# A change to a kernel

A Trainium2 kernel in Tile. Each change is traced through the code before it is run; then its result is given, and at the end why.

## The inputs

From the reference program:

~~~python
kernel_name = 'mk_seq_preln_d2_jaxref_r8_3889a9'
~~~

The reference program's inputs, by name, type and shape:

~~~text
L0_attn_x: float32 [4, 512, 256]
L0_attn_w_project: float32 [768, 256]
L0_attn_w_out: float32 [256, 256]
L0_ffn_router_w: float32 [2048, 256]
L0_ffn_router_b: float32 [2048]
L0_ffn_expert_w: float32 [8, 256, 256]
L0_ffn_expert_b: float32 [8, 256]
L1_attn_w_qkv: float32 [3072, 256]
L1_attn_w_proj: float32 [256, 2048]
L1_ffn_gate_W_packed: int32 [2048, 128]
L1_ffn_gate_scales: float32 [2048, 8]
L1_ffn_up_W_packed: int32 [2048, 128]
L1_ffn_up_scales: float32 [2048, 8]
L1_ffn_down_W_packed: int32 [256, 1024]
L1_ffn_down_scales: float32 [256, 64]
~~~

## The kernel

This version passes the check below. Parts that the changes do not touch are left out, as marked.

~~~python
from contextlib import ExitStack
import concourse.bass as bass
import concourse.tile as tile
from concourse import mybir
from concourse._compat import with_exitstack
from concourse.masks import make_identity
F32 = mybir.dt.float32
BF16 = mybir.dt.bfloat16
I32 = mybir.dt.int32
AF = mybir.ActivationFunctionType
ALU = mybir.AluOpType
AX = mybir.AxisListType
PSUM = bass.MemoryType.PSUM
P = 128
HID = 256
NS, NB = 4, 512
NT = 16
NC = 4
NBLK = 4
EPS = 1e-5
NEG = -1.0e30
NH0 = 16
NE = 8
NKV, HPK = 4, 4
# ... lines 25 to 27 left out
def tile_transformer(
# ... lines 29 to 35 left out
    expert_w: bass.AP,
    w_qkv: bass.AP,
    w_proj: bass.AP,
    gate_w: bass.AP,
    gate_s: bass.AP,
    up_w: bass.AP,
    up_s: bass.AP,
    down_w: bass.AP,
    down_s: bass.AP,
    out: bass.AP,
):
# ... lines 47 to 62 stand in the diff
    )
    fold8 = const.tile([P, 8], F32, name="fold8")
    nc.vector.tensor_reduce(
        fold8, ident.rearrange("p (t b) -> p b t", b=8), AX.X, ALU.add
# ... lines 67 to 78 stand in the diff
        rs = small.tile([P, 4], F32, tag="ln_rs", name=f"ln_rs{j}")
        xn = pool.tile([P, 4, HID], F32, tag="xn", name=f"xn{j}")
        for t in range(4):
            nc.vector.bn_stats(st[:, t, :], xres[:, 4 * j + t, :])
            nc.vector.bn_aggr(mv[:, t, :], st[:, t, :])
        nc.scalar.activation(rs, mv[:, :, 1], AF.Sqrt, bias=eps_t)
        nc.vector.reciprocal(rs, rs)
        for t in range(4):
            src, dst = xres[:, 4 * j + t, :], xn[:, t, :]
            if deinterleave:
                src = src.rearrange("p (k two) -> p two k", two=2)
                dst = dst.rearrange("p (two k) -> p two k", two=2)
            nc.vector.tensor_scalar(
                dst, src, mv[:, t, 0:1], rs[:, t : t + 1], ALU.subtract, ALU.mult
            )
        return xn
    def transposed(xn, hc, ps_pool, tag, name):
        ps = ps_pool.tile([P, 4, P], F32, tag=tag, name=name)
        for t in range(4):
            nc.tensor.transpose(ps[:, t, :], xn[:, t, hc * P : (hc + 1) * P], ident)
        return ps
    def normed_T(j, pool, small, ps_pool, tag, deinterleave=False, out_pool=None):
        xn = layernorm(j, pool, small, deinterleave)
        xT = (out_pool or pool).tile([P, 2, 512], F32, tag="xT", name=f"xT{j}")
        for hc in range(2):
            ps = transposed(xn, hc, ps_pool, tag, f"xT_ps{j}_{hc}")
            nc.scalar.copy(xT[:, hc, :], ps.rearrange("p t q -> p (t q)"))
# ... lines 106 to 159 stand in the diff
        nc.gpsimd.memset(later, 0.0)
        nc.gpsimd.affine_select(
# ... lines 162 to 390 stand in the diff
        sc = pool.tile(shape, F32, tag="dq_s", name=f"dq_s{n}")
        nc.sync.dma_start(out=wi, in_=packed)
        for b in range(8):
            nc.sync.dma_start(out=sc[16 * b : 16 * b + 16], in_=scales(b))
        for half, dst in enumerate((low, high)):
            mi = pool.tile(shape, I32, tag="dq_m", name=f"dq_m{n}_{half}")
            si = pool.tile(shape, I32, tag="dq_i", name=f"dq_i{n}_{half}")
            a = pool.tile(shape, F32, tag="dq_a", name=f"dq_a{n}_{half}")
            b_ = pool.tile(shape, F32, tag="dq_b", name=f"dq_b{n}_{half}")
            if half:
# ... lines 401 to 423 left out
    with ExitStack() as l1:
        wb = l1.enter_context(tc.tile_pool(name="w_l1", bufs=1))
        wqkv = wb.tile([P, 2, NKV, HPK + 2, P], F32, name="wqkv")
        for hc in range(2):
            nc.sync.dma_start(out=wqkv[:, hc], in_=w_qkv[hc * P : (hc + 1) * P])
        wpj = wb.tile([P, NKV * HPK, HID], F32, name="wpj")
        nc.sync.dma_start(out=wpj, in_=w_proj.rearrange("(e p) h -> p e h", p=P))
        c1 = l1.enter_context(tc.tile_pool(name="l1_1", bufs=1))
# ... lines 432 to 519 stand in the diff
            xT = normed_T(j, c1, c1, ps_mm, "mm")
            v = c1.tile([P, 4, NKV, P], F32, tag="v", name=f"v{j}")
            for t in range(4):
                ps = ps_mm.tile([P, 512], F32, tag="mm", name=f"v1_ps{j}_{t}")
                for hc in range(2):
                    nc.tensor.matmul(
                        ps, lhsT=xT[:, hc, t * P : (t + 1) * P], rhs=wqkv[:, hc, :, HPK + 1, :],
                        start=hc == 0, stop=hc == 1,
                    )
                nc.scalar.copy(v[:, t].rearrange("p k d -> p (k d)"), ps)
            state[j] = xT, v, []
        def probs(j, kv):
            xT, _, _ = state[j]
            n = f"{j}_{kv}"
            qT = c1.tile([P, HPK, 512], F32, tag="qT", name=f"qT{n}")
            kT = c1.tile([P, 512], F32, tag="kT", name=f"kT1_{n}")
            for h in range(HPK + 1):
                ps = ps_mm.tile([P, 512], F32, tag="mm", name=f"qk1_ps{n}_{h}")
# ... lines 538 to 543 left out
            ps = ps_mm.tile([P, 4, HPK, 32], F32, tag="mm", name=f"s_{n}")
            for t in range(4):
                for c in range(NC):
                    at = t * P + 32 * c
# ... lines 548 to 556 left out
            sc = c2.tile([P, 16, 4], F32, tag="sc", name=f"sc{n}")
# ... lines 558 to 561 left out
            mx = c2.tile([P, 16], F32, tag="mx", name=f"mx1_{n}")
# ... lines 563 to 576 left out
        def mix(j, kv, pr):
            _, v, ys = state[j]
            if not kv:
                for i in range(2):
                    ys.append(ps_y.tile([P, 2, HID], F32, tag=f"y{i}", name=f"o1_{j}_{i}"))
# ... lines 582 to 592 left out
            avs = [
                ps_mm.tile([P, 4, HPK, 32], F32, tag="mm", name=f"a_{n}_{c}") for c in range(NC)
# ... lines 595 to 602 left out
            oq = oT.rearrange("p h (t c q) -> p c t h q", c=NC, q=32)
            for c in range(NC):
                nc.scalar.copy(oq[:, c], avs[c])
            last = kv == NKV - 1
            for t in range(4):
# ... lines 608 to 614 left out
                if last and t % 2:
                    both = xres[:, 4 * j + t - 1 : 4 * j + t + 1, :]
                    nc.vector.tensor_tensor(both, both, ys[t // 2], ALU.add)
        pending = None
        def attention_part(j, kv):
            nonlocal pending
            if kv == 0:
                if pending is not None:
                    mix(*pending)
                    pending = None
                start_block(j)
            pr = probs(j, kv)
# ... lines 627 to 649 stand in the diff
        d3 = f1.enter_context(tc.tile_pool(name="f1_3", bufs=3))
        ps_gu = f1.enter_context(tc.tile_pool(name="f1_gu", bufs=2, space=PSUM))
        ps_x = f1.enter_context(tc.tile_pool(name="f1_x", bufs=2, space=PSUM))
        ps_o = f1.enter_context(tc.tile_pool(name="f1_o", bufs=2, space=PSUM))
        wd = wd_p.tile([P, NJ, 2, HID], F32, name="wd")
        def inner(j):
            xT = normed_T(j, d2, d2, ps_x, "x", deinterleave=True)
            it = d2.tile([P, NJ, 2, 512], F32, tag="it", name=f"it{j}")
            for jj in range(NJ):
# ... lines 659 to 664 left out
                for par in range(2):
# ... lines 666 to 675 left out
                    th = d3.tile([P, 512], F32, tag="th", name=f"th_{n}")
# ... lines 677 to 680 left out
                    nc.vector.scalar_tensor_tensor(th, th, 1.0, gp, ALU.add, ALU.mult)
                    nc.vector.scalar_tensor_tensor(
                        it[:, jj, par, :], th, 0.5, up, ALU.mult, ALU.mult
                    )
            return it
        def down(j, it):
            for t in range(4):
                ps = ps_o.tile([P, HID], F32, tag="o", name=f"y_{j}_{t}")
                for c in range(2 * NJ):
                    nc.tensor.matmul(
                        ps, lhsT=it[:, c // 2, c % 2, t * P : (t + 1) * P],
# ... lines 692 to 700 stand in the diff
            if pending is not None:
                down(*pending)
            pending = (j, it)
        down(*pending)
def kernel(**inputs):
    import numpy as np
    import concourse.bacc as bacc
    from concourse.bass_utils import run_bass_kernel_spmd
    a = {k: np.asarray(v) for k, v in inputs.items()}
    def inner_units(m):
# ... lines 711 to 717 stand in the diff
        "bias": np.concatenate(
            [
                a["L0_ffn_router_b"].reshape(HID, NE).T.reshape(4, 512),
                a["L0_ffn_expert_b"].reshape(4, 512),
            ]
        ),
        "expert_w": a["L0_ffn_expert_w"].transpose(2, 0, 1),
        "w_qkv": a["L1_attn_w_qkv"].T.reshape(HID, NKV, HPK + 2, P),
        "w_proj": a["L1_attn_w_proj"].T,
        "gate_w": inner_units(a["L1_ffn_gate_W_packed"].T),
        "gate_s": inner_units(a["L1_ffn_gate_scales"].T).reshape(8, 2048),
        "up_w": inner_units(a["L1_ffn_up_W_packed"].T),
        "up_s": inner_units(a["L1_ffn_up_scales"].T).reshape(8, 2048),
        "down_w": a["L1_ffn_down_W_packed"].T.reshape(NJ, P, HID),
        "down_s": a["L1_ffn_down_scales"].T.reshape(NJ, 8, HID),
    }
    nc = bacc.Bacc("TRN2", target_bir_lowering=False, num_devices=1)
    arrays, args = {}, []
    for name, m in laid.items():
        m = np.ascontiguousarray(m)
        arrays[f"in_{name}"] = m
        args.append(
            nc.dram_tensor(
# ... lines 741 to 748 stand in the diff
~~~

## The check

Each version is built for the chip and then run in the instruction-level simulator with its race detector on. The run must end, and the outputs must be finite and agree with the reference within bounds. A version can fail by a data race, a semaphore race, a deadlock, NaN or inf, wrong values, a read of memory that it has not written, or a refusal by the build. The simulator fills memory that was never written with NaN and refuses most reads of bytes that still belong to an earlier tile. Tile gives a tile its slot at its first write; tiles of one tag take their slots in the order in which the code first writes them, while other ready work may be reordered; a deadlock over slots is found when the kernel is built. The race detector takes semaphore waits and drains, with what follows from them, as order. Queue order serves between TensorE's matmuls and transposes, except in the row-tile case below; on another engine it does not order a compute instruction's write after an earlier compute instruction's read, whatever the distance. It also counts as data races, when nothing orders them, two engines on one PSUM bank and 32-partition quadrant, reads included; two matmuls from different row tiles of one tiling mode into one bank and quadrant; and two Pool instructions in which different Q7 cores both read or both write the same 16 partitions, the cores being counted from each operand's start partition. A wait on an engine's compute instruction covers its earlier compute instructions. Most reads of SBUF or PSUM bytes last written under another tensor's name are refused, padding included.

## Change 1, to the kernel above

~~~diff
--- before.py
+++ after.py
@@ -47,16 +47,17 @@
     nc = tc.nc
     const = ctx.enter_context(tc.tile_pool(name="const", bufs=1))
     xres = const.tile([P, NT, HID], F32, name="xres")
-    def x_rows(dram, s, c, j):
-        rows = dram[s, j * P : (j + 1) * P, :].rearrange("(t c b) h -> c b t h", c=NC, b=8)
-        return rows[c]
-    def x_band(s, c, j):
-        at = 32 * c + 8 * s
-        return xres[at : at + 8, 4 * j : 4 * j + 4, :]
+    def load_x(j):
+        nc.sync.dma_start(
+            out=xres[:, 4 * j : 4 * j + 4, :], in_=x[:, 4 * j : 4 * j + 4, :]
+        )
+    load_x(0)
     ident = const.tile([P, P], F32, name="ident")
     make_identity(nc, ident)
     eps_t = const.tile([P, 1], F32, name="eps_t")
     nc.vector.memset(eps_t, EPS)
+    half_t = const.tile([P, 1], F32, name="half_t")
+    nc.vector.memset(half_t, 0.5)
     mask32 = const.tile([P, 32], F32, name="mask32")
     nc.vector.tensor_reduce(
         mask32, ident.rearrange("p (t b) -> p b t", b=32), AX.X, ALU.add
@@ -67,12 +68,16 @@
     )
     mask8 = const.tile([P, NS, 8], F32, name="mask8")
     nc.vector.tensor_copy(mask8, fold8.unsqueeze(1).to_broadcast([P, NS, 8]))
+    dn = ctx.enter_context(ExitStack())
+    ps_dn = dn.enter_context(tc.tile_pool(name="dn", bufs=2, space=PSUM))
     w_ffn0 = ctx.enter_context(ExitStack())
     wa = w_ffn0.enter_context(tc.tile_pool(name="w_ffn0", bufs=1, side="right"))
     rw = wa.tile([P, 2, NE, HID], F32, name="rw")
     ew = wa.tile([P, 2, NE, HID], F32, name="ew")
     bp = wa.tile([P, 512], BF16, name="bp")
     sel = wa.tile([P, 8, P], BF16, name="sel")
+    b1 = w_ffn0.enter_context(tc.tile_pool(name="f0_1", bufs=1, side="right"))
+    b2 = w_ffn0.enter_context(tc.tile_pool(name="f0_2", bufs=2, side="right"))
     def layernorm(j, pool, small, deinterleave=False):
         st = small.tile([P, 4, 6], F32, tag="ln_st", name=f"ln_st{j}")
         mv = small.tile([P, 4, 2], F32, tag="ln_mv", name=f"ln_mv{j}")
@@ -106,54 +111,131 @@
         return xT
     def add_residual(g, ps):
         nc.vector.tensor_tensor(xres[:, g, :], xres[:, g, :], ps, ALU.add)
+    xTs = {}
+    def dense(ps, g, w, pair, bias_at):
+        nc.tensor.matmul(
+            ps, lhsT=sel[:, bias_at + pair, :], rhs=bp, start=True, stop=False
+        )
+        xT = xTs[g // 4]
+        for hc in range(2):
+            nc.tensor.matmul(
+                ps, lhsT=xT[:, hc, (g % 4) * P : (g % 4 + 1) * P],
+                rhs=w[:, hc, 2 * pair : 2 * pair + 2, :].rearrange("p e o -> p (e o)"),
+                start=False, stop=hc == 1,
+            )
+    blocks_done = []
+    logits = {}
+    def router_pair(g, pair):
+        if not pair:
+            if g % 4 == 0:
+                assert g // 4 in blocks_done
+                xTs[g // 4] = normed_T(g // 4, b1, b2, ps_dn, "dn", out_pool=b2)
+            logits[g] = b2.tile([P, NE, HID], F32, tag="lg", name=f"lg{g}")
+        ps = ps_dn.tile([P, 512], F32, tag="dn", name=f"lg_ps{g}_{pair}")
+        dense(ps, g, rw, pair, 0)
+        nc.scalar.copy(
+            logits[g][:, 2 * pair : 2 * pair + 2, :].rearrange("p e o -> p (e o)"), ps
+        )
+    def top2(g):
+        d = logits.pop(g)
+        tt, stt = nc.vector.tensor_tensor, nc.vector.scalar_tensor_tensor
+        hi4 = b1.tile([P, 4, HID], F32, tag="hi4", name=f"hi4_{g}")
+        lo4 = b1.tile([P, 4, HID], F32, tag="lo4", name=f"lo4_{g}")
+        m2 = b1.tile([P, HID], F32, tag="m2", name=f"m2_{g}")
+        gap = b1.tile([P, HID], F32, tag="gap", name=f"gap_{g}")
+        th = b1.tile([P, HID], F32, tag="th", name=f"th_{g}")
+        w1 = b1.tile([P, HID], F32, tag="w1", name=f"w1_{g}")
+        c1 = b2.tile([P, NE], F32, tag="c1", name=f"c1_{g}")
+        c2 = b2.tile([P, NE], F32, tag="c2", name=f"c2_{g}")
+        tt(hi4, d[:, 0:4], d[:, 4:8], ALU.max)
+        tt(lo4, d[:, 0:4], d[:, 4:8], ALU.min)
+        yield True
+        lo2, hi2 = lo4[:, 0:2], lo4[:, 2:4]
+        tt(lo2, lo2, lo4[:, 2:4], ALU.max)
+        tt(hi2, hi4[:, 0:2], hi4[:, 2:4], ALU.max)
+        tt(hi4[:, 0:2], hi4[:, 0:2], hi4[:, 2:4], ALU.min)
+        tt(lo2, lo2, hi4[:, 0:2], ALU.max)
+        tt(gap, hi2[:, 0], hi2[:, 1], ALU.min)
+        tt(m2, lo2[:, 0], lo2[:, 1], ALU.max)
+        tt(m2, m2, gap, ALU.max)
+        tt(gap, hi2[:, 0], hi2[:, 1], ALU.max)
+        tt(gap, gap, m2, ALU.subtract)
+        nc.scalar.activation(th, gap, AF.Tanh, scale=0.5)
+        nc.scalar.activation(w1, th, AF.Identity, bias=half_t, scale=0.5)
+        yield True
+        tt(d, d, m2.unsqueeze(1).to_broadcast([P, NE, HID]), ALU.subtract)
+        left = gap
+        nc.vector.tensor_scalar(left, gap, 0.0, 1.0, ALU.is_equal, ALU.add)
+        tt(left, left, th, ALU.subtract)
+        for e in range(NE):
+            take = b2.tile([P, HID], F32, tag="take", name=f"take_{g}_{e}")
+            stt(
+                take, d[:, e], 0.0, left, ALU.is_equal, ALU.min, accum_out=c2[:, e : e + 1]
+            )
+            if e < NE - 1:
+                tt(left, left, take, ALU.subtract)
+            junk = b2.tile([P, HID], BF16, tag="junk", name=f"junk_{g}_{e}")
+            stt(junk, d[:, e], 0.0, w1, ALU.is_gt, ALU.mult, accum_out=c1[:, e : e + 1])
+            if e == 3:
+                yield True
+        stt(c1, c2, 0.5, c1, ALU.mult, ALU.add)
+        weights[g] = c1
+        yield True
+    weights = {}
+    def expert_pair(g, pair):
+        c = weights[g]
+        ps = ps_dn.tile([P, 2, HID], F32, tag="dn", name=f"eo{g}_{pair}")
+        dense(ps.rearrange("p e o -> p (e o)"), g, ew, pair, 4)
+        for i in range(2):
+            e = 2 * pair + i
+            nc.vector.scalar_tensor_tensor(
+                xres[:, g, :], ps[:, i], c[:, e : e + 1], xres[:, g, :], ALU.mult, ALU.add
+            )
+    def expert_pieces():
+        for pair in range(4):
+            router_pair(0, pair)
+            yield True
+        for g in range(NT):
+            steps = top2(g)
+            for pair in range(4):
+                next(steps)
+                if g + 1 < NT:
+                    router_pair(g + 1, pair)
+                yield True
+            for pair in range(4):
+                expert_pair(g, pair)
+                yield True
+    pieces = expert_pieces()
     with ExitStack() as l0:
         w0 = l0.enter_context(tc.tile_pool(name="w_l0", bufs=1))
         a1 = l0.enter_context(tc.tile_pool(name="l0_1", bufs=1))
         a2 = l0.enter_context(tc.tile_pool(name="l0_2", bufs=2))
-        a6 = l0.enter_context(tc.tile_pool(name="l0_6", bufs=6))
-        ps_sc = l0.enter_context(tc.tile_pool(name="l0_sc", bufs=3, space=PSUM))
-        ps_mm = l0.enter_context(tc.tile_pool(name="l0_mm", bufs=1, space=PSUM))
-        ps_av = l0.enter_context(tc.tile_pool(name="l0_av", bufs=1, space=PSUM))
-        xs = a1.tile([P, NS, 4, HID], F32, name="xs")
+        a3 = l0.enter_context(tc.tile_pool(name="l0_3", bufs=3))
+        ps_sc = l0.enter_context(tc.tile_pool(name="l0_sc", bufs=2, space=PSUM))
+        ps_mm = l0.enter_context(tc.tile_pool(name="l0_mm", bufs=2, space=PSUM))
         wp = w0.tile([P, 2, 768], F32, name="wp")
-        for s in range(NS):
-            eng = nc.scalar if s % 2 else nc.sync
-            for half in range(2):
-                eng.dma_start(
-                    out=xs[:, s, 2 * half : 2 * half + 2, :],
-                    in_=x[s].rearrange("(j p) h -> p j h", p=P)[:, 2 * half : 2 * half + 2],
-                )
-            if s == 0:
-                for hc in range(2):
-                    nc.gpsimd.dma_start(
-                        out=wp[:, hc, :], in_=w_project[hc * P : (hc + 1) * P, :]
-                    )
-        wo = w0.tile([P, 4, HID], F32, name="wo")
-        wq = w0.tile([P, 2, NH0, 32], F32, name="wq")
-        wk = w0.tile([P, 2, NH0, 32], F32, name="wk")
-        nc.gpsimd.memset(wq, 0.0)
-        nc.gpsimd.memset(wk, 0.0)
-        nc.gpsimd.memset(wo, 0.0)
-        for j in range(4):
-            nc.sync.dma_start(
-                out=wo[32 * j : 32 * j + 16, :, :],
-                in_=w_out.rearrange("(g j d) o -> j d g o", j=4, d=16)[j],
-            )
-        for j in range(NBLK):
-            for c in range(NC):
-                for s in range(NS):
-                    nc.sync.dma_start(out=x_band(s, c, j), in_=x_rows(x, s, c, j))
         for hc in range(2):
-            nc.sync.dma_start(out=rw[:, hc], in_=router_w[hc * P : (hc + 1) * P])
-        for hc in range(2):
-            nc.sync.dma_start(out=ew[:, hc], in_=expert_w[hc * P : (hc + 1) * P])
-        quads = ident.rearrange("p (j d) -> p j d", d=32)
-        shift_row = w0.tile([P, 1], F32, name="shift_row")
-        nc.vector.tensor_reduce(
-            shift_row, quads[:, :, 0:1].rearrange("p j d -> p d j"), AX.X, ALU.add
-        )
-        den_col = w0.tile([P, 4], F32, name="den_col")
-        nc.gpsimd.tensor_copy(den_col, quads[:, :, 16])
+            eng = nc.sync if hc else nc.scalar
+            eng.dma_start(out=wp[:, hc, :], in_=w_project[hc * P : (hc + 1) * P, :])
+        wo = w0.tile([P, 2, HID], F32, name="wo")
+        shift_row = mask32[:, 0:1]
+        kall = w0.tile([P, 4, NBLK, NS, P], F32, name="kall")
+        qsb = [w0.tile([P, 2, NS, P], F32, name=f"qs{i}") for i in range(4)]
+        maxes = [w0.tile([P, 4, 4, 32], F32, name=f"mx{i}") for i in range(2)]
+        va = w0.tile([P, NBLK * NS * NH0 * 17 + 15], F32, name="va")
+        per_block = NS * NH0 * 17
+        def blank(j):
+            eng = nc.vector if not j else nc.gpsimd
+            eng.tensor_copy(
+                kall[:, :, j].rearrange("p g s q -> p g (s q)"),
+                shift_row.unsqueeze(1).to_broadcast([P, 4, 512]),
+            )
+            to = va.shape[1] if j == NBLK - 1 else (j + 1) * per_block
+            eng.memset(va[:, j * per_block : to], 1.0)
+        blank(0)
+        for i in range(2):
+            nc.gpsimd.memset(qsb[i], 0.0)
+            nc.gpsimd.memset(maxes[i], 0.0)
         ident_h = w0.tile([P, P], BF16, name="ident_h")
         nc.gpsimd.tensor_copy(ident_h, ident)
         later = w0.tile([P, P], BF16, name="later")
@@ -162,229 +244,292 @@
             out=later, in_=later, compare_op=ALU.is_ge, fill=NEG,
             base=0, pattern=[[-1, P]], channel_multiplier=1,
         )
-        maxes, values_of = [], []
-        for i in range(2):
-            m = w0.tile([P, 4, 4, 32], F32, name=f"mx{i}")
-            nc.gpsimd.memset(m, 0.0)
-            maxes.append(m)
-        for i in range(2):
-            va = w0.tile([P, 4, NH0, 32], F32, name=f"va{i}")
-            nc.gpsimd.memset(va[:, :, :, 16:32], 0.0)
-            nc.gpsimd.memset(va[:, :, :, 16:17], 1.0)
-            values_of.append(va)
-        bs = a1.tile([P, 512], F32, name="bs")
-        br = a1.tile([P, 512], F32, name="br")
-        bh = a1.tile([P, 512], BF16, name="bh")
-        nc.gpsimd.memset(bs, 0.0)
-        nc.gpsimd.memset(bp, 0.0)
-        for i in range(3):
-            nc.sync.dma_start(out=bs[32 * i : 32 * i + 8, :], in_=bias)
-        nc.gpsimd.tensor_copy(bh, bs)
-        nc.gpsimd.tensor_copy(bp[0:32], bh[0:32])
-        nc.gpsimd.tensor_tensor(br, bs, bh, ALU.subtract)
-        nc.gpsimd.tensor_copy(bh, br)
-        nc.gpsimd.tensor_copy(bp[32:64], bh[32:64])
-        nc.gpsimd.tensor_tensor(br, br, bh, ALU.subtract)
-        nc.gpsimd.tensor_copy(bp[64:96], br[64:96])
-        for i in range(8):
-            nc.gpsimd.tensor_copy(sel[:, i, :], mask32[:, i : i + 1].to_broadcast([P, P]))
-        aT = a1.tile([P, 4, NT * NC, NS, 8], F32, name="aT")
-        st = a1.tile([P, 16, 6], F32, name="st")
-        mv = a1.tile([P, 16, 2], F32, name="mv")
-        rs = a1.tile([P, 16], F32, name="rs")
-        def statistics(s0, s1):
-            for s in range(s0, s1):
-                for t in range(4):
-                    nc.vector.bn_stats(st[:, 4 * s + t, :], xs[:, s, t, :])
-                    nc.vector.bn_aggr(mv[:, 4 * s + t, :], st[:, 4 * s + t, :])
-            r = rs[:, 4 * s0 : 4 * s1]
-            nc.scalar.activation(r, mv[:, 4 * s0 : 4 * s1, 1], AF.Sqrt, bias=eps_t)
-            nc.vector.reciprocal(r, r)
-        xTs = {}
-        def sequence(s):
-            xT = a2.tile([P, 2, 512], F32, tag="xT0", name=f"xT0_{s}")
-            for t in range(4):
-                i = 4 * s + t
-                nc.vector.tensor_scalar(
-                    xs[:, s, t, :], xs[:, s, t, :], mv[:, i, 0:1], rs[:, i : i + 1],
-                    ALU.subtract, ALU.mult,
-                )
-            ps = ps_sc.tile([P, 2, 4, P], F32, tag="sc", name=f"x0_ps{s}")
+        nc.gpsimd.memset(qsb[2], 0.0)
+        nc.gpsimd.memset(qsb[3], 0.0)
+        def biases():
+            bs = a2.tile([P, 512], F32, tag="stage", name="bs")
+            br = a2.tile([P, 512], F32, tag="stage", name="br")
+            bh = a2.tile([P, 512], BF16, tag="oq", name="bh")
+            nc.gpsimd.memset(bs, 0.0)
+            nc.gpsimd.memset(bp, 0.0)
+            for i in range(3):
+                nc.sync.dma_start(out=bs[32 * i : 32 * i + 8, :], in_=bias)
+            nc.gpsimd.tensor_copy(bh, bs)
+            nc.gpsimd.tensor_copy(bp[0:32], bh[0:32])
+            nc.gpsimd.tensor_tensor(br, bs, bh, ALU.subtract)
+            nc.gpsimd.tensor_copy(bh, br)
+            nc.gpsimd.tensor_copy(bp[32:64], bh[32:64])
+            nc.gpsimd.tensor_tensor(br, br, bh, ALU.subtract)
+            nc.gpsimd.tensor_copy(bp[64:96], br[64:96])
+            for i in range(8):
+                nc.gpsimd.tensor_copy(sel[:, i, :], mask32[:, i : i + 1].to_broadcast([P, P]))
+        def load_pair(w, dram, n):
+            hc, e = divmod(n, 4)
+            nc.sync.dma_start(
+                out=w[:, hc, 2 * e : 2 * e + 2],
+                in_=dram[hc * P : (hc + 1) * P, 2 * e : 2 * e + 2],
+            )
+        def project(j, xT, half, i):
+            at = 256 * i + 128 * half
+            ps = ps_mm.tile([P, 512], F32, tag="mm", name=f"qk_ps{j}_{half}_{i}")
             for hc in range(2):
-                for t in range(4):
-                    nc.tensor.transpose(
-                        ps[:, hc, t, :], xs[:, s, t, hc * P : (hc + 1) * P], ident
-                    )
-            nc.scalar.copy(xT[:, 0, :], ps[:, 0].rearrange("p t q -> p (t q)"))
-            nc.vector.tensor_copy(xT[:, 1, :], ps[:, 1].rearrange("p t q -> p (t q)"))
-            xTs[s] = xT
-            va = values_of[s % 2]
-            for c in range(0, 4, 2):
-                ps = ps_mm.tile([P, 2, HID], F32, tag="mm", name=f"v_ps{s}_{c}")
-                for i in range(2):
-                    for hc in range(2):
-                        nc.tensor.matmul(
-                            ps[:, i], lhsT=xT[:, hc, (c + i) * P : (c + i + 1) * P],
-                            rhs=wp[:, hc, 512:768], start=hc == 0, stop=hc == 1,
-                        )
-                nc.scalar.copy(
-                    va[:, c : c + 2, :, 0:16], ps.rearrange("p c (h d) -> p c h d", d=16)
-                )
-        unit = {}
-        def project(u):
-            s, g = divmod(u, 4)
-            q0 = a2.tile([P, 512], F32, tag="q0", name=f"q0_{u}")
-            kT = a2.tile([P, 512], F32, tag="kT", name=f"kT_{u}")
-            qa = a2.tile([P, 512], F32, tag="qa", name=f"qa_{u}")
-            ps = ps_sc.tile([P, 2, 512], F32, tag="sc", name=f"qk_ps{u}")
-            for i, w in enumerate((wq, wk)):
+                nc.tensor.matmul(
+                    ps, lhsT=wp[:, hc, at : at + P],
+                    rhs=xT[:, hc].rearrange("p s q -> p (s q)"), start=hc == 0, stop=hc == 1,
+                )
+            stage = a2.tile([P, 512], F32, tag="stage", name=f"stage{j}_{half}_{i}")
+            nc.scalar.copy(stage, ps)
+            for r in range(8):
+                h = 32 * (r % 4)
+                if i:
+                    to = kall[h + 1 : h + 17, 2 * half + r // 4, j]
+                else:
+                    to = qsb[(2 * j + half) % 4][h + 1 : h + 17, r // 4]
+                nc.sync.dma_start(
+                    out=to.rearrange("p s q -> p (s q)"), in_=stage[16 * r : 16 * r + 16]
+                )
+        def values(j, xT, s):
+            ps = ps_mm.tile([P, 2, HID], F32, tag="mm", name=f"v_ps{j}_{s}")
+            for i in range(2):
                 for hc in range(2):
                     nc.tensor.matmul(
-                        ps[:, i],
-                        lhsT=w[:, hc, 4 * g : 4 * g + 4, :].rearrange("p h d -> p (h d)"),
-                        rhs=xTs[s][:, hc, :], start=hc == 0, stop=hc == 1,
-                    )
-            nc.scalar.copy(q0, ps[:, 0])
-            nc.scalar.activation(kT, ps[:, 1], AF.Identity, bias=shift_row)
-            unit[u] = q0, kT, qa, {}
-        def greatest(u, i):
-            q0, kT, qa, _ = unit[u]
-            nk = (i + 1) * P
-            tiles = []
-            for pair in range(2):
-                ps = ps_sc.tile([P, 2, 512], F32, tag="sc", name=f"s1_{u}_{i}_{pair}")
-                tiles.append(ps)
+                        ps[:, i], lhsT=xT[:, hc, s + i], rhs=wp[:, hc, 512:768],
+                        start=hc == 0, stop=hc == 1,
+                    )
+            at = j * per_block
+            to = va[:, at : at + per_block].rearrange("p (s h d) -> p s h d", s=NS, d=17)
+            nc.scalar.copy(
+                to[:, s : s + 2, :, 0:16], ps.rearrange("p s (h d) -> p s h d", d=16)
+            )
+        def prepare(j):
+            xn = layernorm(j, a1, a1)
+            yield True
+            xT = a1.tile([P, 2, NS, P], F32, tag="xT0", name=f"xT0_{j}")
+            for hc in range(2):
+                ps = transposed(xn, hc, ps_mm, "mm", f"x0_ps{j}_{hc}")
+                nc.scalar.copy(
+                    xT[:, hc].rearrange("p s (g b) -> p s g b", b=8),
+                    ps.rearrange("p t q -> p (t q)").rearrange(
+                        "p (g s b) -> p s g b", s=NS, b=8
+                    ),
+                )
+                yield True
+            for half in range(2):
+                for i in range(2):
+                    project(j, xT, half, i)
+                    yield True
+            for s in (0, 2):
+                values(j, xT, s)
+                yield True
+        batches = []
+        for j in range(NBLK):
+            n = (4, 2, 1, 1)[j]
+            for s in range(NS):
+                batches += [(j, s, range(g, g + n)) for g in range(0, 4, n)]
+        NBT = len(batches)
+        open_scores = {}
+        def queries(j, g):
+            return qsb[(2 * j + g // 2) % 4][:, g % 2]
+        def greatest(n):
+            j, s, gs = batches[n]
+            nk = (j + 1) * P
+            tiles = [
+                ps_sc.tile([P, 2, 512], F32, tag="sc", name=f"s1_{n}_{pair}")
+                for pair in range(2)
+            ]
+            for b, g in enumerate(gs):
+                for h in range(4):
+                    r = slice(32 * h, 32 * h + 32)
+                    nc.tensor.matmul(
+                        tiles[h // 2][:, h % 2, b * nk : (b + 1) * nk].rearrange(
+                            "p (c k) -> p c k", k=P
+                        ),
+                        lhsT=queries(j, g)[r, s], rhs=kall[r, g, : j + 1, s, :],
+                        start=b == 0, stop=False,
+                    )
+            open_scores[n] = tiles
+        def mask(n):
+            j, s, gs = batches[n]
+            nk, nb = (j + 1) * P, len(gs)
+            tiles = open_scores.pop(n)
+            for ps in tiles:
                 for h in range(2):
-                    r = 32 * (2 * pair + h)
-                    nc.tensor.matmul(
-                        ps[:, h, :nk], lhsT=q0[r : r + 32, i * P : (i + 1) * P],
-                        rhs=kT[r : r + 32, :nk], start=True, stop=False,
-                    )
+                    for b in range(nb):
+                        to = b * nk + j * P
+                        nc.tensor.matmul(
+                            ps[:, h, to : to + P], lhsT=ident_h, rhs=later,
+                            start=False, stop=b == nb - 1,
+                        )
             for pair, ps in enumerate(tiles):
-                for h in range(2):
-                    nc.tensor.matmul(
-                        ps[:, h, nk - P : nk], lhsT=ident_h, rhs=later, start=False, stop=True
-                    )
                 nc.vector.tensor_reduce(
-                    maxes[u % 2][:, i, 2 * pair : 2 * pair + 2, 0], ps[:, :, :nk],
-                    AX.X, ALU.max,
-                )
-        def shift(u):
-            q0, kT, qa, _ = unit[u]
-            ps = ps_mm.tile([P, 512], F32, tag="mm", name=f"mxT_{u}")
-            for i in range(4):
+                    maxes[n % 2][:, :nb, 2 * pair : 2 * pair + 2, 0].rearrange("p b h -> p h b"),
+                    ps[:, :, : nb * nk].rearrange("p h (b k) -> p h b k", b=nb), AX.X, ALU.max,
+                )
+        def shift(n):
+            j, s, gs = batches[n]
+            ps = ps_mm.tile([P, 4, P], F32, tag="mm", name=f"mxT_{n}")
+            for b in range(len(gs)):
                 nc.tensor.transpose(
-                    ps[:, i * P : (i + 1) * P],
-                    maxes[u % 2][:, i].rearrange("p h d -> p (h d)"), ident,
-                )
-            nc.vector.tensor_tensor(qa, q0, ps, ALU.subtract)
-        def powers(u, c):
-            q0, kT, qa, pts = unit[u]
-            nq = 512 - c * P
-            tiles = []
-            for pair in range(2):
-                ps = ps_sc.tile([P, 2, 512], F32, tag="sc", name=f"s2_{u}_{c}_{pair}")
-                tiles.append(ps)
-                for h in range(2):
-                    r = 32 * (2 * pair + h)
-                    nc.tensor.matmul(
-                        ps[:, h, :nq], lhsT=kT[r : r + 32, c * P : (c + 1) * P],
-                        rhs=qa[r : r + 32, c * P :], start=True, stop=True,
-                    )
+                    ps[:, b], maxes[n % 2][:, b].rearrange("p h d -> p (h d)"), ident
+                )
+            for b in range(0, len(gs), 2):
+                m = min(2, len(gs))
+                g = gs[b]
+                q = qsb[(2 * j + g // 2) % 4][:, g % 2 : g % 2 + m, s, :]
+                nc.vector.tensor_tensor(q, q, ps[:, b : b + m], ALU.subtract)
+        powers_of = {}
+        def powers(n):
+            j, s, gs = batches[n]
+            nk, nb = (j + 1) * P, len(gs)
+            tiles = [
+                ps_sc.tile([P, 2, 512], F32, tag="sc", name=f"s2_{n}_{pair}")
+                for pair in range(2)
+            ]
+            for b, g in enumerate(gs):
+                for c in range(j + 1):
+                    at = b * nk + c * P
+                    for h in range(4):
+                        r = slice(32 * h, 32 * h + 32)
+                        nc.tensor.matmul(
+                            tiles[h // 2][:, h % 2, at : at + P],
+                            lhsT=kall[r, g, c, s, :], rhs=queries(j, g)[r, s],
+                            start=True, stop=True,
+                        )
+            powers_of[n] = []
             for pair, ps in enumerate(tiles):
-                pt = a6.tile([P, 2, 512], F32, tag="pt", name=f"pt_{u}_{c}_{pair}")
-                nc.scalar.activation(pt[:, :, :nq], ps[:, :, :nq], AF.Exp, scale=0.25)
+                pt = a3.tile([P, 2, 512], F32, tag="pt", name=f"pt_{n}_{pair}")
+                nc.scalar.activation(
+                    pt[:, :, : nb * nk], ps[:, :, : nb * nk], AF.Exp, scale=0.25
+                )
+                last = pt[:, :, : nb * nk].rearrange("p h (b k) -> p h b k", b=nb)[
+                    :, :, :, j * P :
+                ]
+                pattern = [[0, 2], [0, nb], [1, P]]
+                if nb == 1:
+                    last, pattern = last[:, :, 0], [[0, 2], [1, P]]
                 nc.gpsimd.affine_select(
-                    out=pt[:, :, :P], in_=pt[:, :, :P], compare_op=ALU.is_ge, fill=0.0,
-                    base=0, pattern=[[0, 2], [1, P]], channel_multiplier=-1,
-                )
-                pts[c, pair] = pt
+                    out=last, in_=last, compare_op=ALU.is_ge, fill=0.0,
+                    base=0, pattern=pattern, channel_multiplier=-1,
+                )
+                powers_of[n].append(pt)
         avs_of = {}
-        def mixed(u, c):
-            s, g = divmod(u, 4)
-            _, _, _, pts = unit[u]
-            nq = 512 - c * P
-            if c == 0:
-                avs_of[u] = ps_av.tile([P, 512], F32, tag="av", name=f"av_{u}")
-            av = avs_of[u]
-            for r in range(4):
-                nc.tensor.matmul(
-                    av[32 * r : 32 * r + 32, c * P :],
-                    lhsT=values_of[s % 2][:, c, 4 * g + r, :],
-                    rhs=pts[c, r // 2][:, r % 2, :nq], start=c == 0, stop=c == 3,
-                )
-            if c == 3:
-                avs = a6.tile([P, 512], F32, tag="avs", name=f"avs_{u}")
-                nc.scalar.copy(avs, av)
-                avs_of[u] = avs
-        def normalise(s):
-            ps = ps_mm.tile([P, 4, 4, 4], F32, tag="mm", name=f"den_{s}")
+        def mixed(n):
+            j, s, gs = batches[n]
+            nb = len(gs)
+            av = ps_mm.tile([P, 4, P], F32, tag="mm", name=f"av_{n}")
+            for b, g in enumerate(gs):
+                for c in range(j + 1):
+                    for r in range(4):
+                        at = c * per_block + (s * NH0 + 4 * g + r) * 17
+                        of = (b * (j + 1) + c) * P
+                        nc.tensor.matmul(
+                            av[32 * r : 32 * r + 32, b], lhsT=va[:, at : at + 32],
+                            rhs=powers_of[n][r // 2][:, r % 2, of : of + P],
+                            start=b == 0 and c == 0, stop=b == nb - 1 and c == j,
+                        )
+            del powers_of[n]
+            if gs[0] == 0:
+                avs_of[j, s] = a2.tile([P, 4, P], F32, tag="avs", name=f"avs_{j}_{s}")
+            nc.scalar.copy(avs_of[j, s][:, gs[0] : gs[0] + nb], av[:, :nb])
+        aTs = {}
+        def divided(j, s):
+            avs = avs_of.pop((j, s))
+            ps = ps_mm.tile([P, NH0, 32], F32, tag="mm", name=f"av_T{j}_{s}")
             for g in range(4):
-                for i in range(4):
-                    nc.tensor.matmul(
-                        ps[:, g, i], lhsT=avs_of[4 * s + g][:, i * P : (i + 1) * P],
-                        rhs=den_col, start=True, stop=True,
-                    )
-            rden = a2.tile([P, 4, 4, 4], F32, tag="rden", name=f"rden_{s}")
-            nc.vector.reciprocal(rden, ps)
-            for g in range(4):
-                wide = a2.tile([P, 4, 4, 32], F32, tag="wide", name=f"wide_{s}_{g}")
-                nc.gpsimd.tensor_copy(
-                    wide.rearrange("p i h d -> p (i h) d"),
-                    rden[:, g].rearrange("p i h -> p (i h)").unsqueeze(2)
-                    .to_broadcast([P, 16, 32]),
-                )
-                ps = ps_mm.tile([P, 4, P], F32, tag="mm", name=f"rdT_{s}_{g}")
-                for i in range(4):
-                    nc.tensor.transpose(
-                        ps[:, i], wide[:, i].rearrange("p h d -> p (h d)"), ident
-                    )
-                nc.vector.tensor_tensor(
-                    aT[:, g, :, s, :],
-                    avs_of[4 * s + g].rearrange("p (g b) -> p g b", b=8),
-                    ps.rearrange("p i (g b) -> p (i g) b", b=8), ALU.mult,
-                )
-        statistics(0, 1)
-        for i, w in enumerate((wq, wk)):
-            for hc in range(2):
-                nc.vector.tensor_copy(
-                    w[:, hc, :, 1:17],
-                    wp[:, hc, i * 256 : (i + 1) * 256].rearrange("p (h d) -> p h d", d=16),
-                )
-        sequence(0)
-        statistics(1, 4)
-        project(0)
-        for i in range(4):
-            greatest(0, i)
-        shift(0)
-        project(1)
-        for u in range(4 * NS):
-            s, g = divmod(u, 4)
-            if g == 1 and s + 1 < NS:
-                sequence(s + 1)
-            for i in range(4):
-                if u + 1 < 4 * NS:
-                    greatest(u + 1, i)
-                powers(u, i)
-                if i:
-                    mixed(u, i - 1)
-                if i == 1 and g == 0 and s:
-                    normalise(s - 1)
-            if u + 1 < 4 * NS:
-                shift(u + 1)
-            mixed(u, 3)
-            if u + 2 < 4 * NS:
-                project(u + 2)
-        normalise(NS - 1)
-        for t in range(NT):
-            ps = ps_sc.tile([P, 2, 512], F32, tag="sc", name=f"o0_{t}")[:, 0, :HID]
-            for g in range(4):
-                nc.tensor.matmul(
-                    ps, lhsT=aT[:, g, NC * t : NC * t + NC].rearrange("p c s b -> p (c s b)"),
-                    rhs=wo[:, g, :],
-                    start=g == 0, stop=g == 3,
-                )
-            add_residual(t, ps)
+                nc.tensor.transpose(
+                    ps[:, 4 * g : 4 * g + 4].rearrange("p h d -> p (h d)"), avs[:, g], ident
+                )
+            rden = a2.tile([P, NH0], F32, tag="rden", name=f"rden_{j}_{s}")
+            nc.vector.reciprocal(rden, ps[:, :, 16])
+            oq = a2.tile([P, NH0, 16], F32, tag="oq", name=f"oq_{j}_{s}")
+            nc.vector.tensor_tensor(
+                oq, ps[:, :, 0:16], rden.unsqueeze(2).to_broadcast([P, NH0, 16]), ALU.mult
+            )
+            yield True
+            if not s:
+                aTs[j] = a1.tile([P, 2, 16, NS, 8], F32, tag="aT", name=f"aT{j}")
+            ps = ps_mm.tile([P, 2, P], F32, tag="mm", name=f"oq_T{j}_{s}")
+            for k in range(2):
+                nc.tensor.transpose(
+                    ps[:, k], oq[:, 8 * k : 8 * k + 8].rearrange("p h d -> p (h d)"), ident
+                )
+            nc.scalar.copy(aTs[j][:, :, :, s, :], ps.rearrange("p k (g b) -> p k g b", b=8))
+            yield True
+            if s == NS - 1:
+                yield from attended(j)
+        def attended(j):
+            for t in (0, 2):
+                ps = ps_mm.tile([P, 2, HID], F32, tag="mm", name=f"o0_{j}_{t}")
+                for i in range(2):
+                    for k in range(2):
+                        nc.tensor.matmul(
+                            ps[:, i],
+                            lhsT=aTs[j][:, k, 4 * (t + i) : 4 * (t + i) + 4].rearrange(
+                                "p g s b -> p (g s b)"
+                            ),
+                            rhs=wo[:, k, :], start=k == 0, stop=k == 1,
+                        )
+                both = xres[:, 4 * j + t : 4 * j + t + 2, :]
+                nc.vector.tensor_tensor(both, both, ps, ALU.add)
+                yield True
+            blocks_done.append(j)
+        load_x(1)
+        for piece in prepare(0):
+            pass
+        nc.sync.dma_start(out=wo, in_=w_out.rearrange("(k p) o -> p k o", p=P))
+        blank(1)
+        greatest(0)
+        mask(0)
+        done = []
+        owed = 0.0
+        for n in range(NBT):
+            j, s, gs = batches[n]
+            new = not n or batches[n - 1][0] != j
+            if new:
+                inputs = prepare(j + 1) if j + 1 < NBLK else iter(())
+                rate = 9 / (2 * sum(b[0] == j for b in batches) - 3)
+                due = 0.0
+            if n + 1 < NBT:
+                if batches[n + 1][0] != j:
+                    for piece in inputs:
+                        pass
+                greatest(n + 1)
+            shift(n)
+            if n + 1 < NBT:
+                mask(n + 1)
+            for slot in range(2):
+                if slot:
+                    powers(n)
+                if done and next(done[0], None) is None:
+                    done.pop(0)
+                due += rate
+                while due >= 1.0:
+                    due -= 1.0
+                    next(inputs, None)
+                if blocks_done:
+                    owed += (0, 1.0, 0.8, 0.8)[j]
+                while owed >= 1.0:
+                    owed -= 1.0
+                    next(pieces)
+            if n:
+                mixed(n - 1)
+                if batches[n - 1][2][-1] == 3:
+                    done.append(divided(*batches[n - 1][:2]))
+            if n < 8:
+                w, dram = (rw, router_w) if n < 4 else (ew, expert_w)
+                load_pair(w, dram, 2 * n % 8)
+                load_pair(w, dram, 2 * n % 8 + 1)
+            if n == 0:
+                biases()
+            if n in (3, 7):
+                blank((n + 1) // 4 + 1)
+            if n in (2, 6):
+                load_x(n // 4 + 2)
+        mixed(NBT - 1)
+        done.append(divided(*batches[NBT - 1][:2]))
+        for results in done:
+            for piece in results:
+                pass
     def dequant(pool, n, packed, scales, low, high):
         shape = list(low.shape)
         wi = pool.tile(shape, I32, tag="dq_w", name=f"dq_w{n}")
@@ -432,88 +577,6 @@
         c2 = l1.enter_context(tc.tile_pool(name="l1_2", bufs=2))
         ps_mm = l1.enter_context(tc.tile_pool(name="l1_mm", bufs=4, space=PSUM))
         ps_y = l1.enter_context(tc.tile_pool(name="l1_y", bufs=1, space=PSUM))
-        ps_o = l1.enter_context(tc.tile_pool(name="f0_o", bufs=2, space=PSUM))
-        f0 = l1.enter_context(ExitStack())
-        b1 = f0.enter_context(tc.tile_pool(name="f0_1", bufs=1, side="right"))
-        b2 = f0.enter_context(tc.tile_pool(name="f0_2", bufs=2, side="right"))
-        xTs = {}
-        def dense(ps, g, w, pair, bias_at):
-            nc.tensor.matmul(
-                ps, lhsT=sel[:, bias_at + pair, :], rhs=bp, start=True, stop=False
-            )
-            xT = xTs[g // 4]
-            for hc in range(2):
-                nc.tensor.matmul(
-                    ps, lhsT=xT[:, hc, (g % 4) * P : (g % 4 + 1) * P],
-                    rhs=w[:, hc, 2 * pair : 2 * pair + 2, :].rearrange("p e o -> p (e o)"),
-                    start=False, stop=hc == 1,
-                )
-        def router(g):
-            if g % 4 == 0:
-                xTs[g // 4] = normed_T(g // 4, b1, b2, ps_mm, "mm", out_pool=b2)
-            lg = b2.tile([P, NE, HID], F32, tag="lg", name=f"lg{g}")
-            for pair in range(4):
-                ps = ps_mm.tile([P, 512], F32, tag="mm", name=f"lg_ps{g}_{pair}")
-                dense(ps, g, rw, pair, 0)
-                nc.scalar.copy(
-                    lg[:, 2 * pair : 2 * pair + 2, :].rearrange("p e o -> p (e o)"), ps
-                )
-            return lg
-        def top2(g, d):
-            tt, stt = nc.vector.tensor_tensor, nc.vector.scalar_tensor_tensor
-            hi4 = b1.tile([P, 4, HID], F32, tag="hi4", name=f"hi4_{g}")
-            lo4 = b1.tile([P, 4, HID], F32, tag="lo4", name=f"lo4_{g}")
-            hi2 = b1.tile([P, 2, HID], F32, tag="hi2", name=f"hi2_{g}")
-            lo2 = b1.tile([P, 2, HID], F32, tag="lo2", name=f"lo2_{g}")
-            m2 = b1.tile([P, HID], F32, tag="m2", name=f"m2_{g}")
-            gap = b1.tile([P, HID], F32, tag="gap", name=f"gap_{g}")
-            w1 = b1.tile([P, HID], F32, tag="w1", name=f"w1_{g}")
-            w2 = b1.tile([P, HID], F32, tag="w2", name=f"w2_{g}")
-            tt(hi4, d[:, 0:4], d[:, 4:8], ALU.max)
-            tt(lo4, d[:, 0:4], d[:, 4:8], ALU.min)
-            tt(hi2, hi4[:, 0:2], hi4[:, 2:4], ALU.max)
-            tt(hi4[:, 0:2], hi4[:, 0:2], hi4[:, 2:4], ALU.min)
-            tt(lo2, lo4[:, 0:2], lo4[:, 2:4], ALU.max)
-            tt(lo2, lo2, hi4[:, 0:2], ALU.max)
-            tt(gap, hi2[:, 0], hi2[:, 1], ALU.min)
-            tt(m2, lo2[:, 0], lo2[:, 1], ALU.max)
-            tt(m2, m2, gap, ALU.max)
-            tt(gap, hi2[:, 0], hi2[:, 1], ALU.max)
-            tt(gap, gap, m2, ALU.subtract)
-            nc.scalar.activation(w1, gap, AF.Sigmoid)
-            nc.scalar.activation(w2, gap, AF.Sigmoid, scale=-1.0)
-            tt(d, d, m2.unsqueeze(1).to_broadcast([P, NE, HID]), ALU.subtract)
-            left = b1.tile([P, HID], F32, tag="left", name=f"left_{g}")
-            nc.vector.tensor_scalar(left, gap, 0.0, None, ALU.is_equal)
-            stt(left, w2, 2.0, left, ALU.mult, ALU.add)
-            c1 = b2.tile([P, NE], F32, tag="c1", name=f"c1_{g}")
-            c2 = b2.tile([P, NE], F32, tag="c2", name=f"c2_{g}")
-            for e in range(NE):
-                take = b2.tile([P, HID], F32, tag="take", name=f"take_{g}_{e}")
-                stt(
-                    take, d[:, e], 0.0, left, ALU.is_equal, ALU.min, accum_out=c2[:, e : e + 1]
-                )
-                if e < NE - 1:
-                    tt(left, left, take, ALU.subtract)
-                junk = b2.tile([P, HID], BF16, tag="junk", name=f"junk_{g}_{e}")
-                stt(junk, d[:, e], 0.0, w1, ALU.is_gt, ALU.mult, accum_out=c1[:, e : e + 1])
-            stt(c1, c2, 0.5, c1, ALU.mult, ALU.add)
-            return c1
-        def experts(g, c):
-            for pair in range(4):
-                ps = ps_o.tile([P, 2, HID], F32, tag="o", name=f"eo{g}_{pair}")
-                dense(ps.rearrange("p e o -> p (e o)"), g, ew, pair, 4)
-                for i in range(2):
-                    e = 2 * pair + i
-                    nc.vector.scalar_tensor_tensor(
-                        xres[:, g, :], ps[:, i], c[:, e : e + 1], xres[:, g, :],
-                        ALU.mult, ALU.add,
-                    )
-        logits = {0: router(0)}
-        def expert_tile(g):
-            if g + 1 < NT:
-                logits[g + 1] = router(g + 1)
-            experts(g, top2(g, logits.pop(g)))
         seen = mask8.rearrange("p s b -> p (s b)").unsqueeze(1).to_broadcast([P, 16, 32])
         state = {}
         def start_block(j):
@@ -627,23 +690,28 @@
             if pending is not None:
                 mix(*pending)
             pending = (j, kv, pr)
-        for k in range(NBLK):
-            for i in range(4):
-                if k:
-                    attention_part(k - 1, i)
-                expert_tile(4 * k + i)
-        f0.close()
+        def some_pieces(n):
+            for _ in range(n):
+                next(pieces, None)
+        some_pieces(8)
+        for j in range(2):
+            for kv in range(NKV):
+                attention_part(j, kv)
+                some_pieces(9)
+        assert next(pieces, None) is None
         w_ffn0.close()
         wc = ctx.enter_context(tc.tile_pool(name="w_ffn1", bufs=1, side="right"))
         wg = wc.tile([P, 2, NJ, 2, P], F32, name="wg")
         wu = wc.tile([P, 2, NJ, 2, P], F32, name="wu")
         dq = l1.enter_context(tc.tile_pool(name="l1_dq", bufs=2))
-        for kv in range(NKV):
-            attention_part(NBLK - 1, kv)
-            for q in (2 * kv, 2 * kv + 1):
+        for j in range(2, NBLK):
+            for kv in range(NKV):
+                attention_part(j, kv)
+                q = NKV * (j - 2) + kv
                 dequant_in(dq, "g", gate_w, gate_s, wg, q)
                 dequant_in(dq, "u", up_w, up_s, wu, q)
         mix(*pending)
+    dn.close()
     with ExitStack() as f1:
         wd_p = f1.enter_context(tc.tile_pool(name="f1_w", bufs=1))
         d2 = f1.enter_context(tc.tile_pool(name="f1_2", bufs=2))
@@ -692,9 +760,9 @@
                         rhs=wd[:, c // 2, c % 2, :], start=c == 0, stop=c == 2 * NJ - 1,
                     )
                 add_residual(4 * j + t, ps)
-            for c in range(NC):
-                for s in range(NS):
-                    nc.sync.dma_start(out=x_rows(out, s, c, j), in_=x_band(s, c, j))
+            nc.sync.dma_start(
+                out=out[:, 4 * j : 4 * j + 4, :], in_=xres[:, 4 * j : 4 * j + 4, :]
+            )
         pending = None
         for j in range(NBLK):
             it = inner(j)
@@ -711,7 +779,8 @@
         m = m.reshape(*m.shape[:-1], NJ, P, 2)
         return np.swapaxes(m, -1, -2)
     laid = {
-        "x": a["L0_attn_x"],
+        "x": a["L0_attn_x"].reshape(NS, NT, NC, 8, HID).transpose(2, 0, 3, 1, 4)
+        .reshape(P, NT, HID),
         "w_project": a["L0_attn_w_project"].T,
         "w_out": a["L0_attn_w_out"].T,
         "router_w": a["L0_ffn_router_w"].reshape(HID, NE, HID).transpose(2, 1, 0),
@@ -741,8 +810,9 @@
                 f"in_{name}", m.shape, mybir.dt.from_np(m.dtype), kind="ExternalInput"
             ).ap()
         )
-    args.append(nc.dram_tensor("out_0", (NS, NB, HID), F32, kind="ExternalOutput").ap())
+    args.append(nc.dram_tensor("out_0", (P, NT, HID), F32, kind="ExternalOutput").ap())
     with tile.TileContext(nc) as tc:
         tile_transformer(tc, *args)
     r = run_bass_kernel_spmd(nc, [arrays], core_ids=[0])
-    return r.results[0]["out_0"]
+    o = np.asarray(r.results[0]["out_0"]).reshape(NC, NS, 8, NT, HID)
+    return np.ascontiguousarray(o.transpose(1, 3, 0, 2, 4)).reshape(NS, NB, HID)
~~~

### Trace

1. Hunks in order.
 - (a) `load_x` replaces the banded loads of `xres`; `half_t` is added.
 - (b) PSUM pool `dn` (bufs 2) opens early; `f0_1` and `f0_2` move to the right side inside `w_ffn0`.
 - (c) Router, top-2 and expert code becomes generator `expert_pieces`, sharing tag "dn".
 - (d) Layer-0 attention becomes block-wise: `kall`, four `qsb`, `va` with stride 17, `maxes`; tags "sc" (2×2 banks), "mm" (2), "pt" (3), "avs", "stage", "oq", "aT".
 - (e) `l1` loses its router code and `ps_o`, and pumps `pieces`.
 - (f) Output is one DMA per block; the host lays out x and out.

2. PSUM banks. In l0: dn 2, sc 2×2 = 4, mm 2; total 8. In l1: mm 4, y0 and y1 2, dn 2; total 8. `dn.close()` comes before f1. Fits.

3. SBUF in l0, in bytes per partition, small tiles rounded to 32.
 - const: 16384+512+128+32+128+32+32 = 17248.
 - wa: 16384+16384+1024+2048 = 35840.
 - f0_1: xn, hi4, lo4 at 4096 each plus four of 1024 = 16384.
 - f0_2: 2×(96+32+32+4096+8192+32+32+1024+512) = 28096.
 - w_l0: 6144+2048+32768+16384+4096+17472+512 = 79424.
 - l0_1: 4096×3+160 = 12448. l0_2: 2×(2048+1024+2048+64) = 10368. l0_3: 12288.
 - Sum: 212096, against about 212,800 (about 208 KiB).
 
 It fits by about 700 bytes. Rounding to 128 bytes would exceed the limit by about 800, so the padding unit is a residual risk. In l1 the right side shrinks, since hi2, lo2, w2 and left went and only th came.

4. Row layout. The host gives partition (c s b) and tile 4j+t. `prepare` reads the transpose as "p (g s b)" with g=(t c), so position in the block is 32t+8c+b, the sequence order. `attended` takes `4 * (t + i)` for four g and flattens "(g s b)", returning to (c s b). The output transpose (1,3,0,2,4) undoes the host layout. Consistent.

5. Are projected heads put in the right rows? Half 0, r=5: head 5, `h`=32, g=1. K goes to `kall[33:49, 1, j]`, Q to `qsb[(2j)%4][33:49, 1]`. `queries(j,1)` picks `g // 2`=0 and `g % 2`=1. Agrees.

6. Does stale row 0 of `qsb` spoil the maxima? Blocks j and j+2 share a slot, and only rows h+1..h+16 are reloaded, so row 32h holds the old −m. `greatest` then yields raw−m_old because `kall` row 32h is 1. The new maximum is m−m_old, and `shift` leaves −m_old−(m−m_old) = −m. Self-correcting.

7. Accumulation bits and row tiles. In `greatest`, head h has its own bank (`tiles[h // 2][:, h % 2]`); b=0 starts, and b=1.. find bits clear and overwrite. For j=0 the four 128-column parts fill 512; j=3 uses one part of 512. The mask matmul adds on columns b·nk+jP only. One bank sees a single row tile of the 32-row mode; `ident_h` uses the full array. In `mixed`, `start=b == 0 and c == 0` occurs once per r, and r is a separate quadrant; the Trainium skill's PSUM page makes clearing per bank and quadrant, so the four groups are independent.

8. Could `va[:, at : at + 32]` read unwritten bytes? Block 0, s=3, h=15: at=63·17=1071, reading to 1103, 15 elements into block 1. `blank(1)` precedes the loop. Block 1 reaches into block 2, blanked at n=3; block 2 into block 3, blanked at n=7. The final head ends at 4352+15, the tile's width. The surplus lands in rows 17..31, never read after the transpose (columns 0:16 and 16 only). Column 16 stays 1.0. Closed.

9. Ordering of fills. `prepare(2)` is created at n=4, after `blank(2)` (n=3) and `load_x(2)` (n=2). `prepare(3)` is created at n=12, after `blank(3)` (n=7) and `load_x(3)` (n=6). Leftover inputs are drained before `greatest` of a new block. `rw` is loaded by n=3 and `ew` by n=7.

10. The assert in `router_pair`. divided(0,0) is appended at n=1; one step per slot makes block 0 done at n=8 slot 1, and block 1 at n=15 slot 1. Pieces: 1 at n=8, 6 in n=9..11, then 0.8 per slot; about 13 by n=15. Block 1 is wanted by piece 29, block 2 by piece 61. All of l0 gives about 58 of 132, and l1 starts with every block done. In l1, 58+8+72 = 138 ≥ 132, so `assert next(pieces, None) is None` holds. `start_block(0)` comes at about 66 pieces (36 needed), `start_block(1)` at about 102 (68 needed).

11. Slots of "avs" (2). avs02 is written at the end of n=3, and avs00 was transposed at n=2; avs10 at n=5, avs02 read at n=5 slot 0; avs12 at n=9, avs10 read at n=9; avs20 at n=13, avs12 read at n=12. Readers always come first in the code.

12. Slots of "pt" (3). `powers(n+1)` writes two while `powers(n)` holds two until `mixed(n)`, coded later. Does pt_{n+1}_1 close a cycle? It waits for pt_n_0, released by `mixed(n)`. That needs both pt_n tiles, an "mm" slot and an "avs" slot. The mm tiles coded between belong to `divided`, `prepare` and nothing reading pt_{n+1}; their copies are ready work, free to go ahead of the held Exp. The next "sc" tiles come after. No cycle, given reordering of ready work.

13. "stage" and "oq". n=0 runs three pieces of `prepare(1)`, with no project; then bs, br and bh take slots, and later stage tiles wait for their Pool readers only. The partial-partition Pool copies each depend on the Pool instruction before them, through bh or br.

14. Top-2 arithmetic. `hi2` overlays `lo4[:, 2:4]` after `tt(lo2, lo2, lo4[:, 2:4], ALU.max)` has read it. w1 = 0.5·tanh(gap/2)+0.5 is the sigmoid; left = 1+(gap==0)−th equals 2·w2+(gap==0). `left = gap` is overwritten after Tanh read it, a tracked dependency. Four `next(steps)` match four yields, and `weights[g]` is set before the last.

15. Operand legality. `shift` subtracts PSUM from SBUF on VectorE; `oq` has one PSUM input; Pool works only on SBUF (`kall`, `va`, `pt`). The affine pattern has as many dims as `last`, for nb=1 too. Fine.

16. Weighing. No certain fault was found. The risks left are the margin of about 700 bytes and the oversubscribed "pt" tag, a build deadlock if ready work could not move. The riskiest new access is the 32-wide `va` read over the block edge, closed by `blank(1)` and `eng.memset(va[:, j * per_block : to], 1.0)`. The forecast is a pass.

Verdict before the run: it passes the check (chance of passing: 72 in 100).

### Result

The version passed the check. It also gave the right result on a Trainium2 chip.

## Why change 1 passed

A near version read memory that it had not written, or went out of bounds:

~~~text
RuntimeError: Attempt to read data for sbuf tensor xres_58 (id: 6) accessed memory that's uninitialized
~~~

From that version to this one:

~~~diff
--- before.py
+++ after.py
@@ -524,6 +524,6 @@
             if n in (3, 7):
                 blank((n + 1) // 4 + 1)
-            if n in (4, 8):
-                load_x(n // 4 + 1)
+            if n in (2, 6):
+                load_x(n // 4 + 2)
         mixed(NBT - 1)
         done.append(divided(*batches[NBT - 1][:2]))
~~~

The easiest place to break is the prefetch of `xres` block 2. `prepare(2)` is created at n=4, where `rate` is 9/(2·8−3) = 9/13, about 0.69. `due` reaches 0.69 in slot 0 and 1.38 in slot 1, so `next(inputs, None)` runs `layernorm(2)` inside n=4, and its `bn_stats` reads `xres[:, 8:12]`.

In the near version `if n in (4, 8):` calls `load_x(2)` at the bottom of that same trip, after the read. A read coded before the write cannot depend on it; Tile follows the access history in code order. That fits the message: "sbuf tensor xres_58 ... accessed memory that's uninitialized". The message names the tensor but no instruction, so `layernorm(2)` is the likely reader.

Here `if n in (2, 6):` with `load_x(n // 4 + 2)` codes the load of block 2 two trips before the read. Block 3 is loaded at n=6. Its first read is at n=13 slot 1 (rate 9/29, four slots), so the near version's load at n=8 would also have preceded it. Blocks 0 and 1 are loaded before the loop. The deciding rule, that SBUF must be written before it is read, comes from the message and the check; the order comes from the code.

The trace in hindsight. The forecast was right. Step 9 decided it: "`load_x(2)` (n=2)" precedes `prepare(2)` at n=4. Step 16 instead ranked the `va` read as riskiest.

Step 1 is false in "move to the right side": the removed lines already had `side="right"`; what changed is that the pools open under `w_ffn0` instead of in `l1`. The other recounted numbers hold: 212096 bytes, about 700 spare, 132 pieces, block 0 done at n=8 slot 1.

Step 3 guessed the 32-byte rounding, and step 12 leaned on ready work being reordered. The passing build settles that the space fits and that the three "pt" slots do not deadlock.

To carry over. When a load is paced by a loop index and its reader by a fractional rate in a generator, work out the trip and slot of the reader's first step, and check that the load is coded before it.
